# A change to a kernel

A Trainium2 kernel in raw Bass. Each change is traced through the code before it is run; then its result is given, and at the end why.

## The inputs

From the reference program:

~~~python
kernel_name = 'mk_audio_tower_d2_tok_audfeat1024_r4_0099a7'
~~~

The reference program's inputs, by name, type and shape:

~~~text
x: float32 [64, 256, 256]
L0_tok_conv_w: float32 [256, 256, 16]
L0_tok_conv_b: float32 [256]
L0_tok_proj_w: float32 [256, 768]
L0_tok_proj_b: float32 [256]
L0_tok_ln_g: float32 [256]
L0_tok_ln_b: float32 [256]
L0_tok_pos_table: float32 [4096, 256]
L0_attn_time_decay: float32 [256]
L0_attn_time_first: float32 [256]
L0_attn_time_mix_k: float32 [256]
L0_attn_time_mix_v: float32 [256]
L0_attn_time_mix_r: float32 [256]
L0_attn_Wk: float32 [256, 256]
L0_attn_Wv: float32 [256, 256]
L0_attn_Wr: float32 [256, 256]
L0_attn_Wo: float32 [256, 256]
L0_ffn_gate_w: float32 [256, 8]
L0_ffn_gate_b: float32 [8]
L0_ffn_expert_w: float32 [8, 256, 256]
L0_ffn_expert_b: float32 [8, 256]
L1_attn_w_ih_0: float32 [1024, 256]
L1_attn_w_hh_0: float32 [1024, 256]
L1_attn_b_0: float32 [1024]
L1_attn_w_ih_1: float32 [1024, 256]
L1_attn_w_hh_1: float32 [1024, 256]
L1_attn_b_1: float32 [1024]
L1_attn_proj_w: float32 [256, 256]
L1_attn_proj_b: float32 [256]
L1_attn_ln_g: float32 [256]
L1_attn_ln_b: float32 [256]
L1_ffn_w_gate: float32 [704, 256]
L1_ffn_w_up: float32 [704, 256]
L1_ffn_w_down: float32 [256, 704]
~~~

## The kernel

This version passes the check below. Parts that the changes do not touch are left out, as marked.

~~~python
from contextlib import ExitStack
import concourse.bass as bass
from concourse import mybir
F32 = mybir.dt.float32
I32 = mybir.dt.int32
ALU = mybir.AluOpType
ACT = mybir.ActivationFunctionType
AX_X = mybir.AxisListType.X
P = 128
SEQ, T, D = 64, 16, 256
BS = 16
ROWS = SEQ * T
TILES = ROWS // P
DC = D // P
CH = 4
CR = ROWS // CH
CT = CR // P
KQ = 4
G = 2
GR = ROWS // G
GT = GR // P
GS = SEQ // G
TP = T + 1
E = 8
INNER = 704
HALF = INNER // 2
IC = (INNER + P - 1) // P
GU = 2 * INNER // P
WP = T - 2
BLK = 16
WN = -(-(GU * D + DC * INNER) // (WP * BLK)) * BLK
EPS = 1e-5
RSQRT_SEED = float(0x5F3759DF)
STICKY = 1.0 - 2.0 ** -23
MAGIC = 2.0 ** 22
def program(nc, a, out):
    with ExitStack() as ctx:
        def sb(name, shape, dt=F32):
            return ctx.enter_context(nc.sbuf_tensor(name, shape, dt))
        def sem(name):
            return ctx.enter_context(nc.semaphore(name))
        arena = sb("arena", [P, 32768])
        xin = arena[:, 0:16384].rearrange("p (s k c r) -> p s k c r", s=2, k=BS, c=DC)
        convw = arena[:, 16384:24576].rearrange("p (k c o) -> p k c o", k=BS, c=DC)
        dev = arena[:, 24576:32768].rearrange("p (b k r) -> p b k r", b=4, k=BS)
        lstm_w = arena[:, 0:8192].rearrange("p (w c u m) -> p w c u m", w=4, c=DC, u=DC)
        w_ff = arena[:, 8192:8192 + WP * WN]
# ... lines 48 to 61 left out
        wgu_t = arena[:, 13472:16288].rearrange("p (c i) -> p c i", c=DC)
        xtp = sb("xtp", [P, DC, SEQ, TP])
        xt = arena[:, 28800:30848].rearrange("p (c r) -> p c r", c=DC)
# ... lines 65 to 75 left out
        xn = sb("xn", [P, TILES, D])
        ident = sb("ident", [P, P])
# ... lines 78 to 94 left out
        ff = arena[:, 21920:24736].rearrange("p (a i) -> p a i", a=4)
# ... lines 96 to 98 left out
        bsc = arena[:, 32384:32768].rearrange("p (a b) -> p a b", a=2)
        ps = ctx.enter_context(nc.psum_tensor("ps", [P, 8, 512], F32))
        yt = comb[:, :, :, :].rearrange("p a b c -> p (a b c)")[:, 0:2048].rearrange("p (c s t) -> p c s t", c=DC, s=SEQ)
        hqt = comb[:, :, :, :].rearrange("p a b c -> p (a b c)")[:, 2048:2048 + IC * P].rearrange("p (c r) -> p c r", c=IC)
        res = mean[:, :, :]
        xflat = xtp[:, :, :, :].rearrange("p c s t -> p (c s t)")
        xtp4 = xflat[:, 0:2048].rearrange("p (j d) -> p j d", j=TILES)
        x_in = [[sem(f"x_in{s}_{q}") for q in range(KQ)] for s in range(2)]
        convw_in = [sem(f"convw_in{q}") for q in range(KQ)]
        small_in = sem("small_in")
        attw_in = sem("attw_in")
        experts_in = sem("experts_in")
        ffw_in = sem("ffw_in")
# ... lines 112 to 128 left out
        offset_added = sem("offset_added")
# ... lines 130 to 161 left out
        hT_ready = [sem("h0T_ready"), sem("h1T_ready")]
        x_used = sem("x_used")
        wq_part = sem("wq_part")
        wq_diff = sem("wq_diff")
        wq_ready = sem("wq_ready")
        wq_turned = sem("wq_turned")
        wqt_ready = sem("wqt_ready")
        state_zero = sem("state_zero")
# ... lines 170 to 177 left out
        lp_ready = sem("lp_ready")
        lp_bias = sem("lp_bias")
        gelu_ready = sem("gelu_ready")
        xq_ready = sem("xq_ready")
        xqt_turned = sem("xqt_turned")
        xqt_ready = sem("xqt_ready")
        gu_ready = sem("gu_ready")
        silu_ready = sem("silu_ready")
        gu_used = sem("gu_used")
        hq_ready = sem("hq_ready")
        hqt_turned = sem("hqt_turned")
        hqt_ready = sem("hqt_ready")
        down_ready = sem("down_ready")
        res_ready = sem("res_ready")
        dve_chain = sem("dve_chain")
        pool_chain = sem("pool_chain")
        act_chain = sem("act_chain")
        def bc(ap, shape):
            return ap.to_broadcast(shape)
        block = ctx.enter_context(nc.Block())
        @block.sync
        def _(sp):
            def load_convw(q):
                sp.dma_start(convw[:, q * 4:q * 4 + 4], a["convw"][:, q * 4:q * 4 + 4]).then_inc(convw_in[q], 16)
            load_convw(0)
            for q in range(KQ):
                sp.dma_start(xin[:, 0, q * 4:q * 4 + 4], a["x"][0, q]).then_inc(x_in[0][q], 16)
            for q in range(1, KQ):
                load_convw(q)
            for q in range(KQ):
                sp.dma_start(xin[:, 1, q * 4:q * 4 + 4], a["x"][1, q]).then_inc(x_in[1][q], 16)
            sp.dma_start(attw[:], a["attw"]).then_inc(attw_in, 16)
            for c in range(2, CH):
                for q in range(KQ):
                    if q == 0:
                        sp.wait_ge(conv_ready, c - 1)
                        sp.wait_ge(max_ready, c - 1)
                        sp.wait_ge(dev_ready, 4 * (c - 1))
                    sp.dma_start(xin[:, c % 2, q * 4:q * 4 + 4], a["x"][c, q]).then_inc(x_in[c % 2][q], 16)
            sp.wait_ge(conv_ready, CH)
            sp.wait_ge(max_ready, CH)
            sp.wait_ge(dev_ready, 4 * CH)
            sp.wait_ge(ss_ready, 4 * CH)
            sp.dma_start(experts, a["experts"]).then_inc(experts_in, 16)
            sp.dma_start(w_gu, a["w_gu"]).then_inc(ffw_in, 16)
            sp.dma_start(w_dn, a["w_dn"]).then_inc(ffw_in, 16)
            sp.dma_start(lstm_w, a["lstm_w"]).then_inc(lstm_in, 16)
            sp.wait_ge(wo_ready, G)
            for l in range(2):
                for u in range(DC):
                    sp.dma_start(lbias[u * SEQ:(u + 1) * SEQ, l], a[f"l_b{l}"][u:u + 1].to_broadcast([SEQ, 4 * P])
                                 ).then_inc(lstm_bias_in, 16)
            for j in range(TILES):
                sp.wait_ge(res_ready, j + 1)
                sp.dma_start(out[j], res[:, j % 2, 0:D]).then_inc(out_done[j % 2], 16)
            for s in range(2):
                sp.wait_ge(out_done[s], 8 * TILES)
        @block.gpsimd
        def _(pool):
            count = [0]
            def link(ins):
                count[0] += 1
                ins.then_inc(pool_chain, 1)
                pool.wait_ge(pool_chain, count[0])
# ... lines 242 to 288 left out
            for n in range(GT * E):
# ... lines 290 to 293 left out
                pool.tensor_tensor(h[:, j], h[:, j], scaled[:, n % 6], ALU.add).then_inc(scaled_used, 1)
            def step_input(t, slot):
                for cc in range(DC):
                    ins = pool.tensor_copy(xstep[:, slot, cc], xt[:, cc, bass.ds(t * SEQ, SEQ)])
                ins.then_inc(xstep_ready, 1)
            def keep_state(t, slot):
                pool.wait_ge(hT_ready[1], t + 2)
                pool.tensor_copy(yt[:, :, :, bass.ds(t, 1)], hT[1][:, slot].unsqueeze(3)).then_inc(y_copied, 1)
            pool.wait_ge(xt3_ready, G)
            step_input(0, 0)
            step_input(1, 1)
            for j in range(TILES):
                ins = pool.tensor_tensor(h[:, j], h[:, j], rows[:, 5, :], ALU.add)
            ins.then_inc(offset_added, 1)
            with pool.Fori(1, T - 2, 2) as t:
                pool.wait_ge(x_used, t)
                step_input(t + 1, 0)
                keep_state(t - 1, 0)
                pool.wait_ge(x_used, t + 1)
                step_input(t + 2, 1)
                keep_state(t, 1)
            keep_state(T - 2, 0)
            keep_state(T - 1, 1)
        @block.scalar
        def _(act_e):
            e = act_e
            NS = [0]
            def small(dst, src):
                NS[0] += 1
                e.dma_start(dst, src).then_inc(small_in, 16)
            e.wait_ge(x_in[0][KQ - 1], 16)
            small(cols[:], a["cols"])
            small(projw[:], a["projw"])
# ... lines 327 to 406 left out
            def lstm_act(l, n):
                e.wait_ge(l_pre[l], n)
                G_, A_ = gat[:, l], act[:, l]
                e.activation(A_[:, 0:256], G_[:, 0:256], ACT.Exp).then_inc(l_act[l], 1)
                e.activation(A_[:, 256:384], G_[:, 256:384], ACT.Tanh).then_inc(l_act[l], 1)
                e.activation(A_[:, 384:512], G_[:, 384:512], ACT.Tanh, scale=0.5).then_inc(l_act[l], 1)
            def lstm_tanh(l, n):
                e.wait_ge(l_cell[l], n)
                e.activation(ltmp[:, l, 3, :], cst[:, l], ACT.Tanh).then_inc(l_tanh[l], 1)
            def keep_turned(l, n, slot):
                e.wait_ge(h_turned[l], n)
                if l == 1:
                    e.wait_ge(y_copied, n)
                e.activation(hT[l][:, slot].rearrange("p c b -> p (c b)"), ps[:, 4 + l, 0:P], ACT.Identity
                             ).then_inc(hT_ready[l], 1)
            def lstm_wave(w, slot):
                lstm_act(0, w + 1)
                lstm_tanh(0, w + 1)
                lstm_act(1, w)
                keep_turned(0, w + 1, slot)
                lstm_tanh(1, w)
            lstm_act(0, 1)
            lstm_tanh(0, 1)
# ... lines 430 to 445 left out
            for n in range(6):
# ... lines 447 to 454 left out
                else:
                    e.activation(wd_t[:, 4, :], ps[:, 6, 0:D], ACT.Identity).then_inc(wqt_ready, 1)
                    ins = e.activation(wd_t[0:64, 5, :], ps[0:64, 6, D:2 * D], ACT.Identity)
                ins.then_inc(wqt_ready, 1)
            for i in range(TILES // 2):
                e.wait_ge(xqt_turned, i + 1)
                e.activation(xt[:, :, 2 * i * P:(2 * i + 2) * P], ps[:, 4 + i].rearrange("p (c r) -> p c r", c=DC),
                             ACT.Identity).then_inc(xqt_ready, 1)
            for j in range(TILES):
                for hf in range(2):
                    n = 2 * j + hf
                    e.wait_ge(gu_ready, n + 1)
                    if n >= 1:
                        e.wait_ge(gu_used, n)
                    e.activation(ff[:, 3, hf * HALF:(hf + 1) * HALF], ps[:, 2 * (n % 2), 0:HALF],
                                 ACT.Silu).then_inc(silu_ready, 1)
                e.wait_ge(hqt_turned, j + 1)
                if j:
                    e.wait_ge(down_ready, j)
                e.activation(hqt[:, 0:4, :].rearrange("p a b -> p (a b)"), ps[:, 4], ACT.Identity).then_inc(hqt_ready, 1)
                e.activation(hqt[:, 4, :], ps[:, 5, 0:P], ACT.Identity).then_inc(hqt_ready, 1)
                e.activation(hqt[0:64, 5, :], ps[0:64, 5, P:2 * P], ACT.Identity).then_inc(hqt_ready, 1)
        @block.vector
        def _(e):
            count = [0]
            def link(ins):
                count[0] += 1
                ins.then_inc(dve_chain, 1)
                e.wait_ge(dve_chain, count[0])
            def stats(src, j0, n):
                for j in range(j0, j0 + n):
                    e.bn_stats(bst[:, j], src(j)).then_inc(dve_chain, 1)
                count[0] += n
                e.wait_ge(dve_chain, count[0])
                for j in range(j0, j0 + n):
                    e.bn_aggr(mv[:, j], bst[:, j]).then_inc(dve_chain, 1)
                count[0] += n
                e.wait_ge(dve_chain, count[0])
            def rsqrt(j0, n):
                v, y, t = rs[:, 0, j0:j0 + n], rs[:, 1, j0:j0 + n], rs[:, 2, j0:j0 + n]
                link(e.tensor_scalar(v, mv[:, j0:j0 + n, 1], EPS, None, ALU.add))
                link(e.tensor_scalar(t.bitcast(I32), v.bitcast(I32), 1, None, ALU.logical_shift_right))
                link(e.tensor_scalar(y.bitcast(I32), t.bitcast(I32), -1.0, RSQRT_SEED, ALU.mult, ALU.add))
                for _ in range(3):
                    link(e.tensor_tensor(t, y, y, ALU.mult))
                    link(e.scalar_tensor_tensor(t, t, -0.5, v, ALU.mult, ALU.mult))
                    link(e.scalar_tensor_tensor(y, t, 1.5, y, ALU.add, ALU.mult))
            def normalize(dst, src, j):
                return e.tensor_scalar(dst, src, mv[:, j, 0:1], rs[:, 1, j:j + 1], ALU.subtract, ALU.mult)
            def layernorm(dst, src, j0, n, done):
                stats(src, j0, n)
                rsqrt(j0, n)
                for j in range(j0, j0 + n):
                    normalize(dst(j), src(j), j).then_inc(done, 1)
            def links(ins, last):
                ins.then_inc(dve_chain, 1)
                count[0] += 1
                if last:
                    e.wait_ge(dve_chain, count[0])
# ... lines 514 to 533 left out
                layernorm(xj, hj, j0, GT, xn1_ready)
            def sums(c):
                for q in range(KQ):
                    e.wait_ge(x_in[c % 2][q], 16 * (c // 2 + 1))
                s = mean[:, c % 2]
                link(e.tensor_reduce(s, xin[:, c % 2].rearrange("p k c r -> p (c r) k"), AX_X, ALU.add))
                e.tensor_scalar(s, s, 1.0 / BS, None, ALU.mult).then_inc(mean_ready, 1)
            def maxima(c):
                if c >= 2:
                    e.wait_ge(proj_ready, c - 1)
                e.tensor_reduce(comb[:, c % 2, 4:6].rearrange("p c r -> p (c r)"),
                                xin[:, c % 2].rearrange("p k c r -> p (c r) k"), AX_X, ALU.max).then_inc(max_ready, 1)
            def square_sums(c):
                for u in range(4):
# ... lines 548 to 662 left out
                        e.wait_ge(expert_used[1], n + 1)
            def third_norm(g):
                layernorm(lambda j: xn[:, j], lambda j: h[:, j], GT * g, GT, xn3_ready)
            def fp4(x, n, tmp, s, ready):
                nb = n // BLK
                xb = x.rearrange("p (b k) -> p b k", k=BLK)
                tb = tmp.rearrange("p (b k) -> p b k", k=BLK)
                scale, inv = bsc[:, s, 0:nb], bsc[:, s, nb:2 * nb]
                link(e.tensor_reduce(scale, xb, AX_X, ALU.max, apply_absolute_value=True))
                link(e.tensor_scalar(scale, scale, 1.0 / 6.0, 1e-12, ALU.mult, ALU.max))
                link(e.reciprocal(inv, scale))
                link(e.tensor_scalar(inv, inv, STICKY, None, ALU.mult))
                link(e.tensor_tensor(xb, xb, bc(inv.unsqueeze(2), [P, nb, BLK]), ALU.mult))
                link(e.tensor_scalar(tmp.bitcast(I32), x.bitcast(I32), 0x7F800000, 0x00400000,
                                     ALU.bitwise_and, ALU.bitwise_or))
                link(e.tensor_scalar(tmp, tmp, 1.5, MAGIC, ALU.max, ALU.mult))
                link(e.tensor_tensor(x, x, tmp, ALU.add))
                link(e.tensor_tensor(x, x, tmp, ALU.subtract))
                e.tensor_tensor(xb, xb, bc(scale.unsqueeze(2), [P, nb, BLK]), ALU.mult).then_inc(ready, 1)
            mixes(0)
            weighted_values(0)
            scans(0)
# ... lines 685 to 701 left out
            def lstm_pre(l, n, bank):
                e.wait_ge(l_sum[l], n)
                e.tensor_tensor(gat[:, l], ps[:, bank], lbias[:, l], ALU.add).then_inc(l_pre[l], 1)
            def lstm_cell(l, n):
                ei, ef, tg, to = (act[:, l, 128 * i:128 * (i + 1)] for i in range(4))
                e.wait_ge(l_act[l], n * 3 - 2)
                e.tensor_tensor(ltmp[:, l, 0], ef, cst[:, l], ALU.mult).then_inc(cell_part[l], 1)
                e.wait_ge(l_act[l], n * 3 - 1)
                e.tensor_tensor(ltmp[:, l, 1], ei, tg, ALU.mult).then_inc(cell_part[l], 1)
                e.wait_ge(cell_part[l], n * 3 - 1)
                e.tensor_tensor(cst[:, l], ltmp[:, l, 0], ltmp[:, l, 1], ALU.add).then_inc(l_cell[l], 1)
                e.wait_ge(l_act[l], n * 3)
                e.tensor_scalar(ltmp[:, l, 2], act[:, l, 384:512], 0.5, 0.5, ALU.mult, ALU.add).then_inc(cell_part[l], 1)
                e.wait_ge(l_tanh[l], n)
                e.wait_ge(cell_part[l], n * 3)
                e.tensor_tensor(hrow[:, l], ltmp[:, l, 2], ltmp[:, l, 3], ALU.mult).then_inc(l_h[l], 1)
            wf_scale, wf_inv, wf_tmp = bsc[:, 0, 0:WN // BLK], bsc[:, 1, 0:WN // BLK], xflat[:, 0:WN]
            def weights_unit(p):
                xb = w_ff.rearrange("p (b k) -> p b k", k=BLK)[:, bass.ds(p * (WN // BLK), WN // BLK)]
                e.tensor_reduce(wf_scale, xb, AX_X, ALU.max, apply_absolute_value=True).then_inc(wq_part, 1)
                e.wait_ge(wq_part, p * 8 + 1)
                e.tensor_scalar(wf_scale, wf_scale, 1.0 / 6.0, 1e-12, ALU.mult, ALU.max).then_inc(wq_part, 1)
                e.wait_ge(wq_part, p * 8 + 2)
                e.reciprocal(wf_inv, wf_scale).then_inc(wq_part, 1)
                e.wait_ge(wq_part, p * 8 + 3)
                e.tensor_scalar(wf_inv, wf_inv, STICKY, None, ALU.mult).then_inc(wq_part, 1)
                e.wait_ge(wq_part, p * 8 + 4)
                e.tensor_tensor(xb, xb, bc(wf_inv.unsqueeze(2), [P, WN // BLK, BLK]), ALU.mult).then_inc(wq_part, 1)
            def weights_round(p):
                xb = w_ff.rearrange("p (b k) -> p b k", k=BLK)[:, bass.ds(p * (WN // BLK), WN // BLK)]
                x = w_ff[:, bass.ds(p * WN, WN)]
                e.wait_ge(wq_part, p * 8 + 5)
                e.tensor_scalar(wf_tmp.bitcast(I32), w_ff.bitcast(I32)[:, bass.ds(p * WN, WN)], 0x7F800000, 0x00400000,
                                ALU.bitwise_and, ALU.bitwise_or).then_inc(wq_part, 1)
                e.wait_ge(wq_part, p * 8 + 6)
                e.tensor_scalar(wf_tmp, wf_tmp, 1.5, MAGIC, ALU.max, ALU.mult).then_inc(wq_part, 1)
                e.wait_ge(wq_part, p * 8 + 7)
                e.tensor_tensor(x, x, wf_tmp, ALU.add).then_inc(wq_part, 1)
                e.wait_ge(wq_part, p * 8 + 8)
                e.tensor_tensor(x, x, wf_tmp, ALU.subtract).then_inc(wq_diff, 1)
                e.wait_ge(wq_diff, p + 1)
                e.tensor_tensor(xb, xb, bc(wf_scale.unsqueeze(2), [P, WN // BLK, BLK]), ALU.mult).then_inc(wq_ready, 1)
            e.wait_ge(ffw_in, 32)
            e.wait_ge(ffpad_made, 1)
            e.wait_ge(lstm_bias_in, 64)
            lstm_pre(0, 1, 0)
            lstm_cell(0, 1)
            with e.Fori(1, T - 2, 2) as t:
                for k in range(2):
                    lstm_pre(0, t + (k + 1), 1 - k)
                    lstm_cell(0, t + (k + 1))
                    weights_unit(t + (k - 1))
                    lstm_pre(1, t + k, 2 + k)
                    lstm_cell(1, t + k)
                    weights_round(t + (k - 1))
            lstm_pre(0, T, 1)
            lstm_cell(0, T)
            for n in (T - 1, T):
# ... lines 760 to 762 left out
                e.wait_ge(lp_ready, j // 2 + 1)
                e.tensor_tensor(xtp4[:, j], ps[:, j // 2, (j % 2) * D:(j % 2 + 1) * D], rows[:, 3, :],
                                ALU.add).then_inc(lp_bias, 1)
            e.wait_ge(offset_added, 1)
            for g in range(G):
                j0, xj = GT * g, (lambda j: xn[:, j])
                for j in range(j0, j0 + GT):
                    e.wait_ge(gelu_ready, j + 1)
                    links(e.tensor_tensor(xn[:, j], xn[:, j], xtp4[:, j], ALU.add), j == j0 + GT - 1)
                stats(xj, j0, GT)
                rsqrt(j0, GT)
                affine(xj, lambda j: xtp4[:, j], rows[:, 4, :], lambda j: h[:, j], lambda j: h[:, j], j0, GT)
                stats(lambda j: h[:, j], j0, GT)
                rsqrt(j0, GT)
                for j in range(j0, j0 + GT):
                    links(normalize(xn[:, j], h[:, j], j), j == j0 + GT - 1)
                fp4(xn[:, j0:j0 + GT].rearrange("p j d -> p (j d)"), GT * D,
                    xflat[:, j0 * D:(j0 + GT) * D], 0, xq_ready)
                e.wait_ge(xq_ready, g + 1)
            for j in range(TILES):
                for hf in range(2):
                    n = 2 * j + hf
                    e.wait_ge(silu_ready, n + 1)
                    if hf == 0 and j:
                        e.wait_ge(hqt_turned, j)
                    x = ff[:, 0, hf * HALF:(hf + 1) * HALF]
                    e.tensor_tensor(x, ff[:, 3, hf * HALF:(hf + 1) * HALF], ps[:, 2 * (n % 2) + 1, 0:HALF],
                                    ALU.mult).then_inc(gu_used, 1)
                    e.wait_ge(gu_used, n + 1)
                    fp4(x, HALF, ff[:, 1, 0:HALF], hf, hq_ready)
                    e.wait_ge(hq_ready, n + 1)
                e.wait_ge(down_ready, j + 1)
                if j >= 2:
                    e.wait_ge(out_done[j % 2], 16 * (j // 2))
                e.tensor_tensor(res[:, j % 2, 0:D], h[:, j], ps[:, 6 + j % 2, 0:D], ALU.add).then_inc(res_ready, 1)
        @block.tensor
        def _(e):
            def chain(dst, pairs):
                for i, (w, x) in enumerate(pairs):
                    ins = e.matmul(dst, w, x, start=(i == 0), stop=(i == len(pairs) - 1))
                return ins
# ... lines 804 to 822 left out
            for c in range(CH):
                if c >= 2:
                    e.wait_ge(conv_used, 2 * (c - 1))
                for k in range(BS):
                    if k % 4 == 0:
                        e.wait_ge(x_in[c % 2][k // 4], 16 * (c // 2 + 1))
                        if c == 0:
                            e.wait_ge(convw_in[k // 4], 16)
                    for cc in range(DC):
# ... lines 832 to 868 left out
            def turn_group(g, done):
                for cc in range(DC):
                    for i in range(GT):
                        ins = e.transpose(ps[:, 6 + cc, i * P:(i + 1) * P],
                                          xn[:, GT * g + i, cc * P:(cc + 1) * P], ident[:])
                ins.then_inc(done, 1)
# ... lines 875 to 924 left out
                turn_group(g, xt3_turned)
            e.wait_ge(lstm_in, 16)
            def turn_weights():
                e.wait_ge(wq_ready, WP)
                for n in range(3):
                    if n:
                        e.wait_ge(wqt_ready, n)
                    for cc in range(DC):
                        for i in range(min(4, GU - 4 * n)):
                            ins = e.transpose(ps[:, 4 + cc, i * P:(i + 1) * P], w_gu[:, 4 * n + i, cc * P:(cc + 1) * P], ident[:])
                    ins.then_inc(wq_turned, 1)
                e.wait_ge(wqt_ready, 3)
                for i in range(3):
                    for k in range(2):
                        ic = 2 * i + k
                        w = min(P, INNER - ic * P)
                        for c in range(DC):
                            ins = e.transpose(ps[0:w, 4 + i, k * D + c * P:k * D + (c + 1) * P],
                                              w_dn[:, c, ic * P:ic * P + w], ident[:])
                    ins.then_inc(wq_turned, 1)
# ... lines 945 to 950 left out
            def input_part(t, slot):
                e.wait_ge(xstep_ready, t + 1)
                products(slot, 0, xstep[:, slot], True, False).then_inc(x_used, 1)
            def recurrent0(t, slot):
                e.wait_ge(hT_ready[0], t + 1)
                products(slot, 1, hT[0][:, 1 - slot], False, True).then_inc(l_sum[0], 1)
            def layer1(t, slot):
                e.wait_ge(hT_ready[0], t + 2)
                products(2 + slot, 2, hT[0][:, slot], True, False)
                e.wait_ge(hT_ready[1], t + 1)
                products(2 + slot, 3, hT[1][:, 1 - slot], False, True).then_inc(l_sum[1], 1)
            def turn_state(l, n):
                e.wait_ge(l_h[l], n)
                e.transpose(ps[:, 4 + l, 0:P], hrow[:, l], ident[:]).then_inc(h_turned[l], 1)
            input_part(0, 0)
            recurrent0(0, 0)
            input_part(1, 1)
            turn_state(0, 1)
            recurrent0(1, 1)
            layer1(0, 0)
            input_part(2, 0)
            turn_state(0, 2)
            with e.Fori(2, T - 2, 2) as t:
                for k in range(2):
                    recurrent0(t + k, k)
                    turn_state(1, t + (k - 1))
                    layer1(t + (k - 1), 1 - k)
                    input_part(t + (k + 1), 1 - k)
                    turn_state(0, t + (k + 1))
            for t in (T - 2, T - 1):
                recurrent0(t, t % 2)
                turn_state(1, t - 1)
                layer1(t - 1, (t - 1) % 2)
                if t + 1 < T:
                    input_part(t + 1, (t + 1) % 2)
                turn_state(0, t + 1)
            turn_state(1, T - 1)
            layer1(T - 1, 1)
            turn_state(1, T)
# ... lines 990 to 994 left out
                if j % 2:
                    ins.then_inc(lp_ready, 1)
            turn_weights()
            e.wait_ge(wqt_ready, 7)
            for i in range(TILES // 2):
                e.wait_ge(xq_ready, i // 2 + 1)
                for cc in range(DC):
                    for k in range(2):
                        ins = e.transpose(ps[:, 4 + i, cc * D + k * P:cc * D + (k + 1) * P],
                                          xn[:, 2 * i + k, cc * P:(cc + 1) * P], ident[:])
                ins.then_inc(xqt_turned, 1)
            e.wait_ge(wqt_ready, 7)
            def gate_up(j):
                if j % 2 == 0:
                    e.wait_ge(xqt_ready, j // 2 + 1)
                for hf in range(2):
                    n = 2 * j + hf
                    if n >= 2:
                        e.wait_ge(gu_used, n - 1)
                    for k in range(2):
                        ins = chain(ps[:, 2 * (n % 2) + k, 0:HALF],
                                    [(xt[:, cc, j * P:(j + 1) * P],
                                      wgu_t[:, cc, k * INNER + hf * HALF:k * INNER + (hf + 1) * HALF])
                                     for cc in range(DC)])
                    ins.then_inc(gu_ready, 1)
            gate_up(0)
            for j in range(TILES):
                if j + 1 < TILES:
                    gate_up(j + 1)
                e.wait_ge(hq_ready, 2 * j + 2)
                if j == 0:
                    e.wait_ge(xqt_ready, TILES // 2)
                else:
                    e.wait_ge(hqt_ready, 3 * j)
                for ic in range(IC):
                    w = min(P, INNER - ic * P)
                    ins = e.transpose(ps[0:w, 4 + ic // 4, (ic % 4) * P:(ic % 4 + 1) * P],
                                      ff[:, 0, ic * P:ic * P + w], ident[:])
                ins.then_inc(hqt_turned, 1)
                e.wait_ge(hqt_ready, 3 * j + 3)
                if j >= 2:
                    e.wait_ge(res_ready, j - 1)
                pairs = [(hqt[0:min(P, INNER - ic * P), ic], wd_t[0:min(P, INNER - ic * P), ic]) for ic in range(IC)]
                chain(ps[:, 6 + j % 2, 0:D], pairs).then_inc(down_ready, 1)
NSMALL = 20
def kernel(**inputs):
    import numpy as np
# ... lines 1042 to 1044 left out
    def halves(w):
        return w.reshape(w.shape[0] // P, P, w.shape[1]).transpose(1, 0, 2)
# ... lines 1047 to 1080 left out
    aps = {k: nc.dram_tensor("in_" + k, v.shape, mybir.dt.from_np(v.dtype), kind="ExternalInput").ap() for k, v in arrays.items()}
    out = nc.dram_tensor("out", (TILES, P, D), F32, kind="ExternalOutput").ap()
# ... lines 1083 to 1086 left out
~~~

## The check

Each version is built for the chip and then run in the instruction-level simulator with its race detector on. The run must end, and the outputs must be finite and agree with the reference within bounds. A version can fail by a data race, a semaphore race, a deadlock, NaN or inf, wrong values, a read of memory that it has not written, or a refusal by the build. The simulator fills memory that was never written with NaN and refuses most reads of bytes that still belong to an earlier tile. The race detector takes semaphore waits and drains, with what follows from them, as order. Queue order serves between TensorE's matmuls and transposes, except in the row-tile case below; on another engine it does not order a compute instruction's write after an earlier compute instruction's read, whatever the distance. It also counts as data races, when nothing orders them, two engines on one PSUM bank and 32-partition quadrant, reads included; two matmuls from different row tiles of one tiling mode into one bank and quadrant; and two Pool instructions in which different Q7 cores both read or both write the same 16 partitions, the cores being counted from each operand's start partition. A wait on an engine's compute instruction covers its earlier compute instructions. Most reads of SBUF or PSUM bytes last written under another tensor's name are refused, padding included.

## Change 1, to the kernel above

~~~diff
--- before.py
+++ after.py
@@ -25,6 +25,7 @@
 INNER = 704
 HALF = INNER // 2
 IC = (INNER + P - 1) // P
+GB = -(-2 * INNER // 512)
 GU = 2 * INNER // P
 WP = T - 2
 BLK = 16
@@ -100,10 +101,15 @@
         ps = ctx.enter_context(nc.psum_tensor("ps", [P, 8, 512], F32))
         yt = comb[:, :, :, :].rearrange("p a b c -> p (a b c)")[:, 0:2048].rearrange("p (c s t) -> p c s t", c=DC, s=SEQ)
         hqt = comb[:, :, :, :].rearrange("p a b c -> p (a b c)")[:, 2048:2048 + IC * P].rearrange("p (c r) -> p c r", c=IC)
+        bscf = bsc[:, :, :].rearrange("p a b -> p (a b)")
+        wf_scale = [bsc[:, 0, 0:WN // BLK], bsc[:, 0, 64:64 + WN // BLK]]
+        wf_inv = bsc[:, 1, 0:WN // BLK]
         res = mean[:, :, :]
         xflat = xtp[:, :, :, :].rearrange("p c s t -> p (c s t)")
+        wf_tmp, wf_x = xflat[:, 0:WN], xflat[:, WN:2 * WN]
         xtp4 = xflat[:, 0:2048].rearrange("p (j d) -> p j d", j=TILES)
         x_in = [[sem(f"x_in{s}_{q}") for q in range(KQ)] for s in range(2)]
+        first_in = [sem("first_in0"), sem("first_in1")]
         convw_in = [sem(f"convw_in{q}") for q in range(KQ)]
         small_in = sem("small_in")
         attw_in = sem("attw_in")
@@ -162,8 +168,17 @@
         hT_ready = [sem("h0T_ready"), sem("h1T_ready")]
         x_used = sem("x_used")
         wq_part = sem("wq_part")
+        wq_inv = sem("wq_inv")
+        wq_unit = sem("wq_unit")
+        wq_bits = sem("wq_bits")
+        wq_magic = sem("wq_magic")
+        wq_sum = sem("wq_sum")
         wq_diff = sem("wq_diff")
-        wq_ready = sem("wq_ready")
+        skip_added = sem("skip_added")
+        xq_diff = sem("xq_diff")
+        hq_diff = sem("hq_diff")
+        wq_scaled = sem("wq_scaled")
+        wf_copied = sem("wf_copied")
         wq_turned = sem("wq_turned")
         wqt_ready = sem("wqt_ready")
         state_zero = sem("state_zero")
@@ -178,6 +193,7 @@
         lp_ready = sem("lp_ready")
         lp_bias = sem("lp_bias")
         gelu_ready = sem("gelu_ready")
+        xq0_ready = sem("xq0_ready")
         xq_ready = sem("xq_ready")
         xqt_turned = sem("xqt_turned")
         xqt_ready = sem("xqt_ready")
@@ -192,6 +208,8 @@
         dve_chain = sem("dve_chain")
         pool_chain = sem("pool_chain")
         act_chain = sem("act_chain")
+        def loads(c, q):
+            return c // 2 + 1 - (c % 2 == 0 and q == 0)
         def bc(ap, shape):
             return ap.to_broadcast(shape)
         block = ctx.enter_context(nc.Block())
@@ -199,11 +217,12 @@
         def _(sp):
             def load_convw(q):
                 sp.dma_start(convw[:, q * 4:q * 4 + 4], a["convw"][:, q * 4:q * 4 + 4]).then_inc(convw_in[q], 16)
-            load_convw(0)
-            for q in range(KQ):
-                sp.dma_start(xin[:, 0, q * 4:q * 4 + 4], a["x"][0, q]).then_inc(x_in[0][q], 16)
+            for k in (0, 2):
+                sp.dma_start(convw[:, k:k + 2], a["convw"][:, k:k + 2]).then_inc(first_in[k // 2], 16)
+                sp.dma_start(xin[:, 0, k:k + 2], a["x"][0, 0][:, k:k + 2]).then_inc(first_in[k // 2], 16)
             for q in range(1, KQ):
                 load_convw(q)
+                sp.dma_start(xin[:, 0, q * 4:q * 4 + 4], a["x"][0, q]).then_inc(x_in[0][q], 16)
             for q in range(KQ):
                 sp.dma_start(xin[:, 1, q * 4:q * 4 + 4], a["x"][1, q]).then_inc(x_in[1][q], 16)
             sp.dma_start(attw[:], a["attw"]).then_inc(attw_in, 16)
@@ -305,15 +324,45 @@
             for j in range(TILES):
                 ins = pool.tensor_tensor(h[:, j], h[:, j], rows[:, 5, :], ALU.add)
             ins.then_inc(offset_added, 1)
+            def weights_unit(p):
+                pool.wait_ge(ffw_in, 32)
+                pool.tensor_copy(wf_x, w_ff[:, bass.ds(p * WN, WN)]).then_inc(wf_copied, 1)
+                pool.wait_ge(wf_copied, 2 * p + 1)
+                pool.wait_ge(wq_inv, p + 1)
+                xb = wf_x.rearrange("p (b k) -> p b k", k=BLK)
+                pool.tensor_tensor(xb, xb, bc(wf_inv.unsqueeze(2), [P, WN // BLK, BLK]), ALU.mult).then_inc(wq_unit, 1)
+            def weights_round(p):
+                x, xb = wf_x, wf_x.rearrange("p (b k) -> p b k", k=BLK)
+                pool.wait_ge(wq_magic, p + 1)
+                pool.tensor_tensor(x, x, wf_tmp, ALU.add).then_inc(wq_sum, 1)
+                pool.wait_ge(wq_sum, p + 1)
+                pool.tensor_tensor(x, x, wf_tmp, ALU.subtract).then_inc(wq_diff, 1)
+                pool.wait_ge(wq_diff, p + 1)
+                pool.tensor_tensor(xb, xb, bc(wf_scale[1].unsqueeze(2), [P, WN // BLK, BLK]), ALU.mult).then_inc(wq_scaled, 1)
+                pool.wait_ge(ffw_in, 32)
+                pool.wait_ge(wq_scaled, p + 1)
+                pool.tensor_copy(w_ff[:, bass.ds(p * WN, WN)], wf_x).then_inc(wf_copied, 1)
             with pool.Fori(1, T - 2, 2) as t:
-                pool.wait_ge(x_used, t)
-                step_input(t + 1, 0)
-                keep_state(t - 1, 0)
-                pool.wait_ge(x_used, t + 1)
-                step_input(t + 2, 1)
-                keep_state(t, 1)
+                for k in range(2):
+                    pool.wait_ge(x_used, t + k)
+                    step_input(t + (k + 1), k)
+                    keep_state(t + (k - 1), k)
+                    weights_unit(t + (k - 1))
+                    weights_round(t + (k - 1))
             keep_state(T - 2, 0)
             keep_state(T - 1, 1)
+            for j in range(GT, TILES):
+                pool.wait_ge(gelu_ready, j + 1)
+                pool.tensor_tensor(xn[:, j], xn[:, j], xtp4[:, j], ALU.add).then_inc(skip_added, 1)
+            def times_scale(x, s, n, diff, count, ready):
+                pool.wait_ge(diff, count)
+                xb = x.rearrange("p (b k) -> p b k", k=BLK)
+                pool.tensor_tensor(xb, xb, bc(bscf[:, s:s + n // BLK].unsqueeze(2), [P, n // BLK, BLK]),
+                                   ALU.mult).then_inc(ready, 1)
+            for j in range(TILES):
+                if j == 2:
+                    times_scale(xn[:, GT:TILES].rearrange("p j d -> p (j d)"), 192, GT * D, xq_diff, 1, xq_ready)
+                times_scale(ff[:, j % 2], (j % 2) * 96, INNER, hq_diff, j + 1, hq_ready)
         @block.scalar
         def _(act_e):
             e = act_e
@@ -422,8 +471,8 @@
             def lstm_wave(w, slot):
                 lstm_act(0, w + 1)
                 lstm_tanh(0, w + 1)
+                keep_turned(0, w + 1, slot)
                 lstm_act(1, w)
-                keep_turned(0, w + 1, slot)
                 lstm_tanh(1, w)
             lstm_act(0, 1)
             lstm_tanh(0, 1)
@@ -456,24 +505,33 @@
                     e.activation(wd_t[:, 4, :], ps[:, 6, 0:D], ACT.Identity).then_inc(wqt_ready, 1)
                     ins = e.activation(wd_t[0:64, 5, :], ps[0:64, 6, D:2 * D], ACT.Identity)
                 ins.then_inc(wqt_ready, 1)
-            for i in range(TILES // 2):
+            def keep_xq(i):
                 e.wait_ge(xqt_turned, i + 1)
-                e.activation(xt[:, :, 2 * i * P:(2 * i + 2) * P], ps[:, 4 + i].rearrange("p (c r) -> p c r", c=DC),
+                e.activation(xt[:, :, 2 * i * P:(2 * i + 2) * P],
+                             ps[:, 7 if i == 1 else 6].rearrange("p (c r) -> p c r", c=DC),
                              ACT.Identity).then_inc(xqt_ready, 1)
+            def silu(j):
+                e.wait_ge(gu_ready, j + 1)
+                if j >= 1:
+                    e.wait_ge(gu_used, j)
+                e.activation(ff[:, 3], ps[:, GB * (j % 2):GB * (j % 2 + 1)].rearrange("p a b -> p (a b)")[:, 0:INNER],
+                             ACT.Silu).then_inc(silu_ready, 1)
+            keep_xq(0)
+            keep_xq(1)
+            silu(0)
+            silu(1)
             for j in range(TILES):
-                for hf in range(2):
-                    n = 2 * j + hf
-                    e.wait_ge(gu_ready, n + 1)
-                    if n >= 1:
-                        e.wait_ge(gu_used, n)
-                    e.activation(ff[:, 3, hf * HALF:(hf + 1) * HALF], ps[:, 2 * (n % 2), 0:HALF],
-                                 ACT.Silu).then_inc(silu_ready, 1)
                 e.wait_ge(hqt_turned, j + 1)
                 if j:
                     e.wait_ge(down_ready, j)
-                e.activation(hqt[:, 0:4, :].rearrange("p a b -> p (a b)"), ps[:, 4], ACT.Identity).then_inc(hqt_ready, 1)
-                e.activation(hqt[:, 4, :], ps[:, 5, 0:P], ACT.Identity).then_inc(hqt_ready, 1)
-                e.activation(hqt[0:64, 5, :], ps[0:64, 5, P:2 * P], ACT.Identity).then_inc(hqt_ready, 1)
+                e.activation(hqt[:, 0:4, :].rearrange("p a b -> p (a b)"), ps[:, 6], ACT.Identity).then_inc(hqt_ready, 1)
+                e.activation(hqt[:, 4, :], ps[:, 7, 0:P], ACT.Identity).then_inc(hqt_ready, 1)
+                e.activation(hqt[0:64, 5, :], ps[0:64, 7, P:2 * P], ACT.Identity).then_inc(hqt_ready, 1)
+                if j == 2:
+                    keep_xq(2)
+                    keep_xq(3)
+                if j + 2 < TILES:
+                    silu(j + 2)
         @block.vector
         def _(e):
             count = [0]
@@ -534,7 +592,11 @@
                 layernorm(xj, hj, j0, GT, xn1_ready)
             def sums(c):
                 for q in range(KQ):
-                    e.wait_ge(x_in[c % 2][q], 16 * (c // 2 + 1))
+                    if c == 0 and q == 0:
+                        e.wait_ge(first_in[0], 32)
+                        e.wait_ge(first_in[1], 32)
+                    else:
+                        e.wait_ge(x_in[c % 2][q], 16 * loads(c, q))
                 s = mean[:, c % 2]
                 link(e.tensor_reduce(s, xin[:, c % 2].rearrange("p k c r -> p (c r) k"), AX_X, ALU.add))
                 e.tensor_scalar(s, s, 1.0 / BS, None, ALU.mult).then_inc(mean_ready, 1)
@@ -663,11 +725,11 @@
                         e.wait_ge(expert_used[1], n + 1)
             def third_norm(g):
                 layernorm(lambda j: xn[:, j], lambda j: h[:, j], GT * g, GT, xn3_ready)
-            def fp4(x, n, tmp, s, ready):
+            def fp4(x, n, tmp, s, diff, between=None):
                 nb = n // BLK
                 xb = x.rearrange("p (b k) -> p b k", k=BLK)
                 tb = tmp.rearrange("p (b k) -> p b k", k=BLK)
-                scale, inv = bsc[:, s, 0:nb], bsc[:, s, nb:2 * nb]
+                scale, inv = bscf[:, s:s + nb], bscf[:, s + nb:s + 2 * nb]
                 link(e.tensor_reduce(scale, xb, AX_X, ALU.max, apply_absolute_value=True))
                 link(e.tensor_scalar(scale, scale, 1.0 / 6.0, 1e-12, ALU.mult, ALU.max))
                 link(e.reciprocal(inv, scale))
@@ -677,8 +739,9 @@
                                      ALU.bitwise_and, ALU.bitwise_or))
                 link(e.tensor_scalar(tmp, tmp, 1.5, MAGIC, ALU.max, ALU.mult))
                 link(e.tensor_tensor(x, x, tmp, ALU.add))
-                link(e.tensor_tensor(x, x, tmp, ALU.subtract))
-                e.tensor_tensor(xb, xb, bc(scale.unsqueeze(2), [P, nb, BLK]), ALU.mult).then_inc(ready, 1)
+                if between:
+                    between()
+                e.tensor_tensor(x, x, tmp, ALU.subtract).then_inc(diff, 1)
             mixes(0)
             weighted_values(0)
             scans(0)
@@ -715,32 +778,23 @@
                 e.wait_ge(l_tanh[l], n)
                 e.wait_ge(cell_part[l], n * 3)
                 e.tensor_tensor(hrow[:, l], ltmp[:, l, 2], ltmp[:, l, 3], ALU.mult).then_inc(l_h[l], 1)
-            wf_scale, wf_inv, wf_tmp = bsc[:, 0, 0:WN // BLK], bsc[:, 1, 0:WN // BLK], xflat[:, 0:WN]
-            def weights_unit(p):
+            def weights_scale(p, first=False):
                 xb = w_ff.rearrange("p (b k) -> p b k", k=BLK)[:, bass.ds(p * (WN // BLK), WN // BLK)]
-                e.tensor_reduce(wf_scale, xb, AX_X, ALU.max, apply_absolute_value=True).then_inc(wq_part, 1)
-                e.wait_ge(wq_part, p * 8 + 1)
-                e.tensor_scalar(wf_scale, wf_scale, 1.0 / 6.0, 1e-12, ALU.mult, ALU.max).then_inc(wq_part, 1)
-                e.wait_ge(wq_part, p * 8 + 2)
-                e.reciprocal(wf_inv, wf_scale).then_inc(wq_part, 1)
-                e.wait_ge(wq_part, p * 8 + 3)
-                e.tensor_scalar(wf_inv, wf_inv, STICKY, None, ALU.mult).then_inc(wq_part, 1)
-                e.wait_ge(wq_part, p * 8 + 4)
-                e.tensor_tensor(xb, xb, bc(wf_inv.unsqueeze(2), [P, WN // BLK, BLK]), ALU.mult).then_inc(wq_part, 1)
-            def weights_round(p):
-                xb = w_ff.rearrange("p (b k) -> p b k", k=BLK)[:, bass.ds(p * (WN // BLK), WN // BLK)]
-                x = w_ff[:, bass.ds(p * WN, WN)]
-                e.wait_ge(wq_part, p * 8 + 5)
-                e.tensor_scalar(wf_tmp.bitcast(I32), w_ff.bitcast(I32)[:, bass.ds(p * WN, WN)], 0x7F800000, 0x00400000,
-                                ALU.bitwise_and, ALU.bitwise_or).then_inc(wq_part, 1)
-                e.wait_ge(wq_part, p * 8 + 6)
-                e.tensor_scalar(wf_tmp, wf_tmp, 1.5, MAGIC, ALU.max, ALU.mult).then_inc(wq_part, 1)
-                e.wait_ge(wq_part, p * 8 + 7)
-                e.tensor_tensor(x, x, wf_tmp, ALU.add).then_inc(wq_part, 1)
-                e.wait_ge(wq_part, p * 8 + 8)
-                e.tensor_tensor(x, x, wf_tmp, ALU.subtract).then_inc(wq_diff, 1)
-                e.wait_ge(wq_diff, p + 1)
-                e.tensor_tensor(xb, xb, bc(wf_scale.unsqueeze(2), [P, WN // BLK, BLK]), ALU.mult).then_inc(wq_ready, 1)
+                e.tensor_reduce(wf_scale[0], xb, AX_X, ALU.max, apply_absolute_value=True).then_inc(wq_part, 1)
+                e.wait_ge(wq_part, p * 3 + 1)
+                if not first:
+                    e.wait_ge(wq_scaled, p)
+                e.tensor_scalar(wf_scale[1], wf_scale[0], 1.0 / 6.0, 1e-12, ALU.mult, ALU.max).then_inc(wq_part, 1)
+                e.wait_ge(wq_part, p * 3 + 2)
+                e.reciprocal(wf_inv, wf_scale[1]).then_inc(wq_part, 1)
+                e.wait_ge(wq_part, p * 3 + 3)
+                e.tensor_scalar(wf_inv, wf_inv, STICKY, None, ALU.mult).then_inc(wq_inv, 1)
+            def weights_steps(p):
+                e.wait_ge(wq_unit, p + 1)
+                e.tensor_scalar(wf_tmp.bitcast(I32), wf_x.bitcast(I32), 0x7F800000, 0x00400000,
+                                ALU.bitwise_and, ALU.bitwise_or).then_inc(wq_bits, 1)
+                e.wait_ge(wq_bits, p + 1)
+                e.tensor_scalar(wf_tmp, wf_tmp, 1.5, MAGIC, ALU.max, ALU.mult).then_inc(wq_magic, 1)
             e.wait_ge(ffw_in, 32)
             e.wait_ge(ffpad_made, 1)
             e.wait_ge(lstm_bias_in, 64)
@@ -750,10 +804,10 @@
                 for k in range(2):
                     lstm_pre(0, t + (k + 1), 1 - k)
                     lstm_cell(0, t + (k + 1))
-                    weights_unit(t + (k - 1))
+                    weights_scale(t + (k - 1))
                     lstm_pre(1, t + k, 2 + k)
                     lstm_cell(1, t + k)
-                    weights_round(t + (k - 1))
+                    weights_steps(t + (k - 1))
             lstm_pre(0, T, 1)
             lstm_cell(0, T)
             for n in (T - 1, T):
@@ -763,38 +817,59 @@
                 e.wait_ge(lp_ready, j // 2 + 1)
                 e.tensor_tensor(xtp4[:, j], ps[:, j // 2, (j % 2) * D:(j % 2 + 1) * D], rows[:, 3, :],
                                 ALU.add).then_inc(lp_bias, 1)
-            e.wait_ge(offset_added, 1)
-            for g in range(G):
+            def lstm_norm(g):
                 j0, xj = GT * g, (lambda j: xn[:, j])
-                for j in range(j0, j0 + GT):
-                    e.wait_ge(gelu_ready, j + 1)
-                    links(e.tensor_tensor(xn[:, j], xn[:, j], xtp4[:, j], ALU.add), j == j0 + GT - 1)
+                if g == 0:
+                    e.wait_ge(offset_added, 1)
+                    for j in range(j0, j0 + GT):
+                        e.wait_ge(gelu_ready, j + 1)
+                        links(e.tensor_tensor(xn[:, j], xn[:, j], xtp4[:, j], ALU.add), j == j0 + GT - 1)
+                else:
+                    e.wait_ge(skip_added, GT)
                 stats(xj, j0, GT)
                 rsqrt(j0, GT)
                 affine(xj, lambda j: xtp4[:, j], rows[:, 4, :], lambda j: h[:, j], lambda j: h[:, j], j0, GT)
+            def last_norm(g):
+                j0 = GT * g
                 stats(lambda j: h[:, j], j0, GT)
                 rsqrt(j0, GT)
                 for j in range(j0, j0 + GT):
                     links(normalize(xn[:, j], h[:, j], j), j == j0 + GT - 1)
+            def quantise(g):
+                j0 = GT * g
                 fp4(xn[:, j0:j0 + GT].rearrange("p j d -> p (j d)"), GT * D,
-                    xflat[:, j0 * D:(j0 + GT) * D], 0, xq_ready)
-                e.wait_ge(xq_ready, g + 1)
-            for j in range(TILES):
-                for hf in range(2):
-                    n = 2 * j + hf
-                    e.wait_ge(silu_ready, n + 1)
-                    if hf == 0 and j:
-                        e.wait_ge(hqt_turned, j)
-                    x = ff[:, 0, hf * HALF:(hf + 1) * HALF]
-                    e.tensor_tensor(x, ff[:, 3, hf * HALF:(hf + 1) * HALF], ps[:, 2 * (n % 2) + 1, 0:HALF],
-                                    ALU.mult).then_inc(gu_used, 1)
-                    e.wait_ge(gu_used, n + 1)
-                    fp4(x, HALF, ff[:, 1, 0:HALF], hf, hq_ready)
-                    e.wait_ge(hq_ready, n + 1)
+                    xflat[:, j0 * D:(j0 + GT) * D], 192, xq_diff if g else dve_chain)
+            def residual(j):
                 e.wait_ge(down_ready, j + 1)
                 if j >= 2:
                     e.wait_ge(out_done[j % 2], 16 * (j // 2))
-                e.tensor_tensor(res[:, j % 2, 0:D], h[:, j], ps[:, 6 + j % 2, 0:D], ALU.add).then_inc(res_ready, 1)
+                e.tensor_tensor(res[:, j % 2, 0:D], h[:, j], ps[:, 7, D:2 * D], ALU.add).then_inc(res_ready, 1)
+            def inner(j):
+                e.wait_ge(silu_ready, j + 1)
+                if j >= 2:
+                    e.wait_ge(hqt_turned, j - 1)
+                x = ff[:, j % 2]
+                e.tensor_tensor(x, ff[:, 3], ps[:, GB * (j % 2):GB * (j % 2 + 1)].rearrange("p a b -> p (a b)")[:, INNER:2 * INNER],
+                                ALU.mult).then_inc(gu_used, 1)
+                e.wait_ge(gu_used, j + 1)
+                fp4(x, INNER, ff[:, 2], (j % 2) * 96, hq_diff, between=(lambda: residual(j - 1)) if j else None)
+            lstm_norm(0)
+            last_norm(0)
+            quantise(0)
+            count[0] += 1
+            e.wait_ge(dve_chain, count[0])
+            xb = xn[:, 0:GT].rearrange("p j (b k) -> p (j b) k", k=BLK)
+            e.tensor_tensor(xb, xb, bc(bscf[:, 192:192 + GT * D // BLK].unsqueeze(2), [P, GT * D // BLK, BLK]),
+                            ALU.mult).then_inc(xq0_ready, 1)
+            e.wait_ge(xq0_ready, 1)
+            lstm_norm(1)
+            inner(0)
+            last_norm(1)
+            inner(1)
+            quantise(1)
+            for j in range(2, TILES):
+                inner(j)
+            residual(TILES - 1)
         @block.tensor
         def _(e):
             def chain(dst, pairs):
@@ -824,8 +899,10 @@
                 if c >= 2:
                     e.wait_ge(conv_used, 2 * (c - 1))
                 for k in range(BS):
-                    if k % 4 == 0:
-                        e.wait_ge(x_in[c % 2][k // 4], 16 * (c // 2 + 1))
+                    if c == 0 and k in (0, 2):
+                        e.wait_ge(first_in[k // 2], 32)
+                    elif k % 4 == 0:
+                        e.wait_ge(x_in[c % 2][k // 4], 16 * loads(c, k // 4))
                         if c == 0:
                             e.wait_ge(convw_in[k // 4], 16)
                     for cc in range(DC):
@@ -925,7 +1002,7 @@
                 turn_group(g, xt3_turned)
             e.wait_ge(lstm_in, 16)
             def turn_weights():
-                e.wait_ge(wq_ready, WP)
+                e.wait_ge(wf_copied, 2 * WP)
                 for n in range(3):
                     if n:
                         e.wait_ge(wqt_ready, n)
@@ -968,22 +1045,22 @@
             turn_state(0, 1)
             recurrent0(1, 1)
             layer1(0, 0)
+            turn_state(0, 2)
             input_part(2, 0)
-            turn_state(0, 2)
             with e.Fori(2, T - 2, 2) as t:
                 for k in range(2):
                     recurrent0(t + k, k)
                     turn_state(1, t + (k - 1))
                     layer1(t + (k - 1), 1 - k)
+                    turn_state(0, t + (k + 1))
                     input_part(t + (k + 1), 1 - k)
-                    turn_state(0, t + (k + 1))
             for t in (T - 2, T - 1):
                 recurrent0(t, t % 2)
                 turn_state(1, t - 1)
                 layer1(t - 1, (t - 1) % 2)
+                turn_state(0, t + 1)
                 if t + 1 < T:
                     input_part(t + 1, (t + 1) % 2)
-                turn_state(0, t + 1)
             turn_state(1, T - 1)
             layer1(T - 1, 1)
             turn_state(1, T)
@@ -995,47 +1072,53 @@
                 if j % 2:
                     ins.then_inc(lp_ready, 1)
             turn_weights()
-            e.wait_ge(wqt_ready, 7)
-            for i in range(TILES // 2):
-                e.wait_ge(xq_ready, i // 2 + 1)
+            def turn_xq(i):
+                if i < 2:
+                    e.wait_ge(xq0_ready, 1)
+                else:
+                    e.wait_ge(xq_ready, 1)
+                    e.wait_ge(xqt_ready, i)
                 for cc in range(DC):
                     for k in range(2):
-                        ins = e.transpose(ps[:, 4 + i, cc * D + k * P:cc * D + (k + 1) * P],
+                        ins = e.transpose(ps[:, 7 if i == 1 else 6, cc * D + k * P:cc * D + (k + 1) * P],
                                           xn[:, 2 * i + k, cc * P:(cc + 1) * P], ident[:])
                 ins.then_inc(xqt_turned, 1)
-            e.wait_ge(wqt_ready, 7)
             def gate_up(j):
                 if j % 2 == 0:
                     e.wait_ge(xqt_ready, j // 2 + 1)
-                for hf in range(2):
-                    n = 2 * j + hf
-                    if n >= 2:
-                        e.wait_ge(gu_used, n - 1)
-                    for k in range(2):
-                        ins = chain(ps[:, 2 * (n % 2) + k, 0:HALF],
-                                    [(xt[:, cc, j * P:(j + 1) * P],
-                                      wgu_t[:, cc, k * INNER + hf * HALF:k * INNER + (hf + 1) * HALF])
-                                     for cc in range(DC)])
-                    ins.then_inc(gu_ready, 1)
+                if j >= 2:
+                    e.wait_ge(gu_used, j - 1)
+                for b in range(GB):
+                    n = min(512, 2 * INNER - 512 * b)
+                    ins = chain(ps[:, GB * (j % 2) + b, 0:n],
+                                [(xt[:, cc, j * P:(j + 1) * P], wgu_t[:, cc, 512 * b:512 * b + n]) for cc in range(DC)])
+                ins.then_inc(gu_ready, 1)
+            e.wait_ge(wqt_ready, 7)
+            turn_xq(0)
+            turn_xq(1)
             gate_up(0)
+            gate_up(1)
             for j in range(TILES):
-                if j + 1 < TILES:
-                    gate_up(j + 1)
-                e.wait_ge(hq_ready, 2 * j + 2)
+                e.wait_ge(hq_ready, j + 1)
                 if j == 0:
-                    e.wait_ge(xqt_ready, TILES // 2)
+                    e.wait_ge(xqt_ready, 2)
                 else:
                     e.wait_ge(hqt_ready, 3 * j)
                 for ic in range(IC):
                     w = min(P, INNER - ic * P)
-                    ins = e.transpose(ps[0:w, 4 + ic // 4, (ic % 4) * P:(ic % 4 + 1) * P],
-                                      ff[:, 0, ic * P:ic * P + w], ident[:])
+                    if ic == 4 and j:
+                        e.wait_ge(res_ready, j)
+                    ins = e.transpose(ps[0:w, 6 + ic // 4, (ic % 4) * P:(ic % 4 + 1) * P],
+                                      ff[:, j % 2, ic * P:ic * P + w], ident[:])
                 ins.then_inc(hqt_turned, 1)
                 e.wait_ge(hqt_ready, 3 * j + 3)
-                if j >= 2:
-                    e.wait_ge(res_ready, j - 1)
                 pairs = [(hqt[0:min(P, INNER - ic * P), ic], wd_t[0:min(P, INNER - ic * P), ic]) for ic in range(IC)]
-                chain(ps[:, 6 + j % 2, 0:D], pairs).then_inc(down_ready, 1)
+                chain(ps[:, 7, D:2 * D], pairs).then_inc(down_ready, 1)
+                if j == 2:
+                    turn_xq(2)
+                    turn_xq(3)
+                if j + 2 < TILES:
+                    gate_up(j + 2)
 NSMALL = 20
 def kernel(**inputs):
     import numpy as np
~~~

### Trace

1. The diff, hunk by hunk.
- `GB` = ceil(1408/512) = 3. New views: `bscf` (flat `bsc`), `wf_scale[0/1]`, `wf_inv`, `wf_x = xflat[:, WN:2*WN]`.
- New semaphores: `first_in`, `wq_inv`, `wq_unit`, `wq_bits`, `wq_magic`, `wq_sum`, `wq_scaled`, `wf_copied`, `skip_added`, `xq_diff`, `hq_diff`, `xq0_ready`.
- SP: the first input quarter is split in two; `loads` corrects the counts.
- Pool: weight scaling through `wf_x` inside the Fori; skip adds for tiles 4..7; `times_scale`.
- ACT: `keep_turned(0)` earlier; `keep_xq` on banks 6/7; whole-tile `silu`; hqt copies from banks 6 and 7.
- Vector: `weights_scale`/`weights_steps`; `fp4` without its last multiply; `residual` inside `inner`.
- PE: `first_in` waits; `turn_state(0)` before `input_part`; `turn_xq` on banks 6/7; gate/up on banks 0-2 and 3-5; down product in bank 7, columns 256:512.

2. First loads. Each `first_in[i]` gets one convw DMA and one x DMA, 32 in all, and both PE (k = 0, 2) and `sums(0)` wait for 32. The Trainium skill's "DMA: Bandwidth & Descriptors" warns that partial counts of two DMAs in flight prove nothing; here the full total is awaited. `x_in[0][0]` now starts with chunk 2: `loads(2,0)` = 1 and `loads(2,1)` = 2. Chunk 1 gives 1. The counts close.

3. Weight slices. WN = ceil(4224/224)*16 = 304, so there are 19 blocks. t runs 1,3,..,13, so p is 0..13. `wf_copied` gains two per p: 1 and 2 at p=0, 13 and 14 at p=6, 27 and 28 at p=13. PE waits for 2*14 = 28. `wq_part` gains 3 per p, matching `p * 3 + 1` and onward. `bsc` ranges 0:19, 64:83 and 192:211 are disjoint.

4. Can Pool overwrite `wf_x` for p while its copy-back of p-1 still reads it? `weights_unit` has no direct wait on `wf_copied` 2p. At Pool trip u (p = u-1), `step_input(u+1)` follows the old copy-back. PE's `input_part(u+1)` waits for `xstep_ready` u+2, and PE issues `turn_state(1,u)` after it. ACT's `keep_turned(1,u)` waits for `h_turned[1]`, and `keep_state(u-1)` waits for `hT_ready[1]` u+1. A wait on a compute instruction covers its engine's earlier compute instructions, so the chain reaches the copy-back. For u=7: xstep 9, turn 7, hT 8. Ordered.

5. Other weight operands. Vector writes `wf_inv` for p+1 after `wq_unit` p+1. It writes `wf_scale[1]` after `wq_scaled` p. `wf_tmp` is rewritten after `wq_unit` p+2, which follows Pool's two reads. Copy-back waits for `wq_scaled` and comes after `wq_magic`, hence after Vector's reduction of the slice. The first read of `wf_x` waits for `wf_copied` 2p+1. All Pool operands are SBUF, so they are legal.

6. Can the recurrence deadlock? Vector's `weights_steps(u-1)` needs Pool past `keep_state(u-1)`, hence `turn_state(1,u)`. PE reaches it after `recurrent0(u+1)`, which needs `cell(0,u+1)`, issued earlier in that Vector trip. `cell(1,u)` is also earlier. The place of `keep_turned(1)` on ACT is in left-out lines; placed after its wave it blocks nothing. No printed cycle.

7. Transition. Vector writes `xtp4` over `wf_x` after `lp_ready`. The projection consumes `yt`, whose last states come from Pool after the last round, but the waits lie in left-out lines 990-994. `skip_added` reaches 4 before `lstm_norm(1)`. `quantise(0)` uses xflat 0:1024, while Pool reads 1024:2048, so they are disjoint. `offset_added` is still awaited.

8. Quantiser scratch. `bscf` uses 0:88, 96:184 and 192:320, within 384. `inner(2)` rewrites row 0 after `hqt_turned` 1, which follows Pool's scaling and PE's read. `ff[:, 2]` is scratch; ordinary chained waits separate its uses. `quantise(0)` increments `dve_chain`, and the caller adds one to `count` and waits. Fine.

9. Gate/up banks. Tile j uses 3*(j%2) onward, widths 512, 512 and 384, each chain inside one bank. `silu` reads columns 0:704 and Vector 704:1408, sharing the middle bank, but Vector waits for `silu_ready` j+1. `gate_up(j)` waits for `gu_used` j-1, releasing the pair used by j-2. `silu(j)` waits for `gu_used` j before replacing `ff[:, 3]`. Closed.

10. Bank 7. Transposes ic 4,5 for j wait for `res_ready` j, after `residual(j-1)`. The down chain waits for `hqt_ready` 3j+3, after ACT's bank-7 reads. At j=3 those numbers are 3 and 12. `residual(j)` waits for `down_ready` j+1. Closed for the down product and its neighbours.

11. Bank 6 around j=2. PE issues `turn_xq(2)` and `turn_xq(3)`, both choosing `7 if i == 1 else 6`, hence bank 6. `turn_xq(3)` waits for `xqt_ready` 3, so it follows ACT's `keep_xq(2)`. ACT then runs `keep_xq(3)`, which reads bank 6 and raises `xqt_ready` to 4. What makes PE wait for 4 before writing bank 6 again?
- `gate_up(4)` waits for `xqt_ready` 4//2+1 = 3 and `gu_used` 3. Neither covers `keep_xq(3)`.
- PE trip j=3 waits for `hq_ready` 4 and `hqt_ready` 9. The ninth hqt copy is before `keep_xq(2)` on ACT.
- The next PE instruction is the transpose of ic=0 into `ps[0:w, 6, 0:128]`.

12. Could `hq_ready` 4 carry the missing order? Pool's `times_scale` for j=3 waits for `hq_diff` 4, from `inner(3)`. That waits for `silu_ready` 4, which is `silu(3)`, issued by ACT at the end of its j=1 trip, before `keep_xq(3)`. It also waits for `hqt_turned` 2, and its `residual(2)` waits for `down_ready` 3, issued before `turn_xq(2)`. Pool's preceding work depends on `xq_diff` 1 and `hq_diff` 3. None follows `keep_xq(3)`. The first later wait for 4 is `gate_up(6)`, at the end of trip j=4.

13. Thus PE's j=3 transposes write bank 6 on all quadrants with nothing ordering them after ACT's read of bank 6. The Trainium skill's "PSUM — Partial Sum Buffer" says two engines on the same bank and quadrant must be kept apart, and that distinct engines are not held apart by the chip. Timing may separate them, but waits and drains do not. The early pair is safe, since j=0 waits for `xqt_ready` 2; the later pair has no equivalent.

14. Weighing. The weights pipeline, space, counters and bank 7 close on printed lines, with the left-out waits of steps 6 and 7 not used as faults. The missing order on bank 6 between `keep_xq(3)` and the j=3 transposes exists on every schedule in terms of waits. Values would probably come out right by timing, so the forecast is that the race detector reports a data race.

Verdict before the run: it fails with a data race (chance of passing: 7 in 100).

### Result

The version failed with a data race.

~~~text
PsumBankConflict: PSUM bank conflict (core 0): PE WRITE(ps) and the earlier Activation READ(ps) both use PSUM bank 6, partitions 0-31, and nothing orders them: the earlier instruction is Activation instruction #301 and engine PE is only synchronized with Activation instructions through #300.
Prior Instruction I-834 : ACT Activation wait:S[xqt_turned]>=4 out=[dt.float32@arena_set+29568:[[32768, 128], [1024, 2], [1, 256]]] in=[dt.float32@ps_set+3072:[[4096, 128], [1, 512]], 0, 1, 0] func=ActivationFunctionType.Identity  update:S[xqt_ready]++1
Current Instruction I-3012 :  PE Matmult wait:S[hqt_ready]>=9 out=[dt.float32@ps_set+3072:[[4096, 128], [1, 128]]] in=[dt.float32@ident_set:[[128, 128], [1, 128]], dt.float32@arena_set+22624:[[32768, 128], [1, 128]]] start_tensor_calc=True stop_tensor_calc=True is_transpose=True tile_size=(128, 128) tile_position=(0, 0) 
~~~

## Trying a fix

Steps 11 to 13 found this fault: Activation #301, I-834, is `keep_xq(3)` reading bank 6; I-3012 is the ic=0 transpose of j=3, synchronized only through #300. A repair needs `xqt_ready` 4 before it; earlier, `gate_up(4)` would wait needlessly.

~~~diff
--- before.py
+++ after.py
@@ -1105,4 +1105,6 @@
                 else:
                     e.wait_ge(hqt_ready, 3 * j)
+                    if j == 3:
+                        e.wait_ge(xqt_ready, TILES // 2)
                 for ic in range(IC):
                     w = min(P, INNER - ic * P)
~~~

Waiting for `xqt_ready` 4 orders the j=3 transposes after `keep_xq(3)`, and later PE writes inherit that. No cycle arises: `keep_xq(3)` needs only `xqt_turned` 4 and earlier ACT work, while `turn_xq(3)` is issued before PE's j=3 trip. The total of `xqt_ready` is four, so the count is reachable. The other bank reuses close on printed waits; what remains is a later fault hidden by this stop, or one resting on left-out lines. Chance of passing: 88 in 100.

The patched version passed the check.

The run confirms that the added wait for `xqt_ready` 4 orders PE's j=3 writes after `keep_xq(3)`, for the check; the patched version was not run on a chip. It cures the fault and keeps the whole change. It gives up no permitted overlap, because both accesses need bank 6. The wait for 4 in `gate_up(6)` is now already met.

## Why change 1 failed

The deciding rule is the check's rule on PSUM, and the Trainium skill's page "PSUM — Partial Sum Buffer" backs it: accesses by two engines to one bank and quadrant need an order. The chip does not arbitrate. If these accesses overlap, it raises `PSUM_COLLISION` and the read can return wrong data.

Before the change, the turns used banks `4 + i`, and the j=0 wait was for `TILES // 2`, that is 4.

The trace in hindsight. The forecast of a data race was right. Steps 11 and 12 decided it: step 11 looked for a printed wait that covers the last reader of bank 6, and step 12 excluded the route through `hq_ready` 4.

Steps 6 and 7 rested partly on left-out lines. The patched version differs from the failing one only by the added wait, so its pass settles for the check that the recurrence ends and that the `wf_x` handover is ordered. Step 14's remark that values would probably come out right by timing stays a guess, because the run stopped at the race.

To carry over. When a change lets PSUM results share a bank, or splits one total wait into partial ones, check for each bank and 32-partition quadrant that waits put the next access by another engine after every earlier access. The wait may be on the last earlier instruction's own increment or on that of a compute instruction that follows it on its engine, directly or through another engine; the increment before it is not enough.
